# A change to a kernel

A Trainium2 kernel in raw Bass. Each change is traced through the code before it is run; then its result is given, and at the end why.

## The inputs

From the reference program:

~~~python
kernel_name = 'mk_gnn_preln_d2_gnn_r8_95fdd9'
~~~

The reference program's inputs, by name, type and shape:

~~~text
x: float32 [6250, 128]
src: int32 [106250]
dst: int32 [106250]
edge_attr_128: float32 [106250, 128]
L0_gnn_W1: float32 [128, 128]
L0_gnn_b1: float32 [128]
L0_gnn_W2: float32 [128, 128]
L0_gnn_b2: float32 [128]
L1_gnn_W_msg: float32 [256, 128]
L1_gnn_b_msg: float32 [128]
L1_gnn_W_upd: float32 [256, 128]
L1_gnn_b_upd: float32 [128]
L1_gnn_gamma: float32 [128]
L1_gnn_beta: float32 [128]
~~~

## The kernel

This version passes the check below. Parts that the changes do not touch are left out, as marked.

~~~python
import concourse.bass as bass
from concourse import mybir
from contextlib import ExitStack
P = 128
TILES = 8
W = 96
RING = 4
CB = 4
CH = CB * P
HT = 16
PAD_DST = 16384
PAD_LIMIT = 8192
EPS = 1e-5
def gnn_program(nc, x, src, dst, edge, W1, b1, W2, b2, W_msg, b_msg, W_upd, b_upd, gamma, beta, out):
    f32, i32, bf16 = mybir.dt.float32, mybir.dt.int32, mybir.dt.bfloat16
    ALU, ACT, AX = mybir.AluOpType, mybir.ActivationFunctionType, mybir.AxisListType
    N = x.shape[0]
    E = src.shape[0]
    SE = P * TILES
    NS = -(-E // (SE * RING)) * RING
    FULL = E // SE
    LAST = E - FULL * SE
    assert NS == FULL + 1 and LAST > 0 and NS <= P
    BODIES = NS // RING
    NCH = -(-N // CH)
    NB = NCH * CB
    NP = NB * P
    assert NCH >= 5 and NS == 2 * RING * NCH
# ... lines 29 to 39 stand in the diff
            return ctx.enter_context(nc.sbuf_tensor(name, shape, dt))
        def sem(name):
            return ctx.enter_context(nc.semaphore(name))
        w1 = sb("w1", [P, P])
        w2 = sb("w2", [P, P])
        w_node = sb("w_node", [P, 2 * P])
        w_edge = sb("w_edge", [P, P])
        w_mean = sb("w_mean", [P, P])
        b1_col = sb("b1_col", [P, 1])
        b2_bc = sb("b2_bc", [P, P])
        bmsg_bc = sb("bmsg_bc", [P, P])
        bupd_col = sb("bupd_col", [P, 1])
        gamma_bc = sb("gamma_bc", [P, P])
        beta_bc = sb("beta_bc", [P, P])
        ident = sb("ident", [P, P])
        ones = sb("ones", [P, P])
        zeros = sb("zeros", [P, CH])
# ... lines 57 to 63 left out
        eps_col = sb("eps_col", [P, 1])
# ... lines 65 to 75 left out
        x_sb = sb("x_sb", [P, NB, P])
        acc = sb("acc", [P, NP])
        dinv_bc = sb("dinv_bc", [P, NP])
        rc_bc = sb("rc_bc", [P, NP])
        node_u = sb("node_u", [P, NB, P])
        hT_all = node_u[:, :, :].rearrange("p b f -> p (b f)")
        hb_all = dinv_bc[:, :].rearrange("p (b f) -> p b f", f=P)
        count = sb("count", [P, NB])
        dinv = sb("dinv", [P, NB])
# ... lines 85 to 87 left out
        rstd = sb("rstd", [P, NB])
        nmr = sb("nmr", [P, NB])
        acc_bf = acc[:, :].bitcast(bf16)
        iota_hist = acc_bf[:, 0:P * HT].rearrange("p (v t) -> p v t", t=HT)
        oh_lo = acc_bf[:, P * HT:3 * P * HT].rearrange("p (h v t) -> p h v t", h=2, t=HT)
        oh_hi = acc_bf[:, 3 * P * HT:(3 * P + 2 * HI) * HT].rearrange("p (h v t) -> p h v t", h=2, t=HT)
        C = NS * TILES
        assert 4 * C <= NP
        dst_col, hi_i, lo_i = [dinv_bc[:, n * C:(n + 1) * C].bitcast(i32) for n in range(3)]
        hilo = dinv_bc[:, 3 * C:4 * C].bitcast(bf16)
# ... lines 98 to 103 left out
        edgeT = sb("edgeT", [P, 2, CH])
        oh = sb("oh", [P, TILES, W])
        z = sb("z", [P, 2, CH])
        st = sb("st", [P, 2, CH])
        hT = sb("hT", [P, 2, CH])
        y = sb("y", [P, 2, CH])
        stats = sb("stats", [P, 2, CB, 6])
        cmv = sb("cmv", [P, 2, CB, 2])
        cstd = sb("cstd", [P, 2, CB])
        crstd = sb("crstd", [P, 2, CB])
        cnmr = sb("cnmr", [P, 2, CB])
        banks = [ctx.enter_context(nc.psum_tensor(f"bank{i}", [P, 512], f32)) for i in range(8)]
# ... lines 116 to 134 left out
        s_u = sem("s_u")
        s_t1 = sem("s_t1")
        s_stored = sem("s_stored")
        s_selfT = sem("s_selfT")
        s_acc0 = sem("s_acc0")
        s_diag = sem("s_diag")
        s_dbc = sem("s_dbc")
        s_dbcc = sem("s_dbcc")
        s_xb = sem("s_xb")
# ... lines 144 to 149 left out
        s_z = sem("s_z")
        s_zr = sem("s_zr")
        s_zw = sem("s_zw")
        s_t = sem("s_t")
        s_c = {n: sem("s_c_" + n) for n in
               ("z", "tr", "zero", "x2", "bn", "std", "rstd", "h", "hT", "hTc", "hTa", "hw", "t3", "hb")}
# ... lines 156 to 173 left out
        s_own = sem("s_own")
# ... lines 175 to 180 left out
        s_d = {n: sem("s_d_" + n) for n in
               ("z", "mm", "u", "tr", "bn", "std", "rstd", "n", "g", "b", "fin")}
        s_started_act = sem("s_started_act")
        end_banks = [banks[7], banks[0]]
        block = ctx.enter_context(nc.Block())
        def bc_free(ap, n):
# ... lines 187 to 196 stand in the diff
            lags = [lag for lag, _ in steps]
            def turn(t):
                for lag, step in steps:
                    c = t - lag
                    if 0 <= c < NCH:
                        step(c, c, c % 2, c // 2)
            first = max(lags) + 2
            pairs = max(0, (NCH - first - peel) // 2)
            if pairs < 2:
                pairs = 0
            for t in range(first if pairs else NCH + max(lags)):
                turn(t)
            if pairs:
                with eng.Fori(1, pairs + 1) as i:
                    for b in range(2):
                        for lag, step in steps:
                            at = first - 2 + b - lag
                            step(2 * i + at, 2, at % 2, i + at // 2)
                for t in range(first + 2 * pairs, NCH + max(lags)):
                    turn(t)
# ... lines 217 to 251 stand in the diff
        N_BIASES = 6
        def from_psum(b):
            return [banks[b + h][:, :].rearrange("p (j s) -> p s j", s=P)[:, 0:NS, :] for h in range(2)]
        @block.sync
        def _(sp):
            sp.wait_ge(s_pad, 1)
            rows = FULL * SE
            sp.dma_start(dst_rows[0:FULL, :], dst[0:rows].rearrange("(s e) -> s e", e=SE)).then_inc(s_idx[0], 16)
            sp.dma_start(dst_rows[FULL:NS, SE - LAST:SE], dst[rows:E].rearrange("(s e) -> s e", s=1)).then_inc(s_idx[0], 16)
            sp.dma_start(src_rows[0:FULL, :], src[0:rows].rearrange("(s e) -> s e", e=SE)).then_inc(s_idx[1], 16)
            sp.dma_start(src_rows[FULL:NS, :], src[E - SE:E].rearrange("(s e) -> s e", s=1)).then_inc(s_idx[1], 16)
            sp.wait_ge(s_pad, 2)
            sp.dma_start(x_sb[:, 0:XB, :], x[0:XB * P, :].rearrange("(b p) f -> p b f", p=P)).then_inc(s_x, 16)
            sp.dma_start(x_sb[0:XR, XB, :], x[XB * P:N, :]).then_inc(s_x, 16)
            def load_edges(i, u, row, wait):
                if wait:
                    sp.wait_ge(s_eT, 2 * RING * i - 2 * RING + 2 * u + 2)
                sp.dma_start(edges[:, u, :, :].rearrange("p j f -> p (j f)"),
# ... lines 270 to 277 stand in the diff
                load_edges(0, u, slice(u * SE, (u + 1) * SE), False)
            with sp.Fori(1, BODIES - 1) as i:
                for u in range(RING):
                    load_edges(i, u, bass.ds(i * (RING * SE) + u * SE, SE), True)
            i = BODIES - 1
            for u in range(RING):
# ... lines 284 to 290 stand in the diff
            pool.memset(x_sb[:, XB:NB, :], 0.0).then_inc(s_pad, 1)
            pool.iota(iota_i[:, :], pattern=[[1, P]], base=0, channel_multiplier=0).then_inc(s_pool0, 1)
            pool.iota(window_i[:, :], pattern=[[W, NW]], base=0, channel_multiplier=0).then_inc(s_pool0, 1)
            pool.iota(least_i[:, :], pattern=[[0, 1]], base=-CH, channel_multiplier=CH // (2 * RING)).then_inc(s_pool0, 1)
# ... lines 295 to 299 left out
            pool.memset(zeros[:, :], 0.0).then_inc(s_pool0, 1)
            pool.memset(eps_col[:, :], EPS).then_inc(s_pool0, 1)
            next_supertile = counter(pool, s_started_pool)
            def gather_phase(ph):
                def body(i, first, last):
                    for u in range(RING):
# ... lines 306 to 312 stand in the diff
                                out=G[:, u, j, :], out_offset=None, in_=tables[ph % 2],
                                in_offset=bass.IndirectOffsetOnAxis(ap=idx_ring[:, u, j:j + 1], axis=0),
                            ).then_inc(s_g[u], 16)
                gather_loop(pool, body)
            for ph in range(3):
                gather_phase(ph)
        @block.scalar
        def _(act):
            for dram, tile in ((W1, w1[:, :]), (W2, w2[:, :]),
                               (W_msg[0:P, :], w_node[:, 0:P]), (W_upd[0:P, :], w_node[:, P:2 * P]),
                               (W_msg[P:2 * P, :], w_edge[:, :]), (W_upd[P:2 * P, :], w_mean[:, :])):
                act.dma_start(tile, dram).then_inc(s_loads, 16)
            for dram, tile in ((b1, b1_col), (b_upd, bupd_col)):
                act.dma_start(tile[:, :], dram.rearrange("(p o) -> p o", o=1)).then_inc(s_loads, 16)
            for dram, tile in ((b2, b2_bc), (b_msg, bmsg_bc), (gamma, gamma_bc), (beta, beta_bc)):
                act.dma_start(tile[:, :], dram.rearrange("(o f) -> o f", o=1).to_broadcast([P, P])).then_inc(s_loads, 16)
            act.wait_ge(s_idx[1], 32)
            act.activation(src_f, src_rows, ACT.Copy).then_inc(s_srcf, 1)
            act.wait_ge(s_idxT, 2)
            for b, ps in enumerate(from_psum(2)):
                last = act.activation(src_col[:, :, 4 * b:4 * b + 4], ps, ACT.Copy)
# ... lines 334 to 336 left out
            def first_mean(c, n, h, m):
                for k in range(CB):
                    last = act.activation(node_u[:, bass.ds(c * CB + k, 1), :], x_sb[:, bass.ds(c * CB + k, 1), :],
                                          ACT.Copy, scale=-1.0 / P,
                                          accum_out=neg_mean[:, bass.ds(c * CB + k, 1)])
                last.then_inc(s_mean, 1)
            def first_squares(c, n, h, m):
                act.wait_ge(s_mean, c + 1)
                for k in range(CB):
                    last = act.activation(rc_bc[:, bass.ds((c * CB + k) * P, P)], x_sb[:, c * CB + k, :], ACT.Square,
                                          bias=neg_mean[:, bass.ds(c * CB + k, 1)],
                                          accum_out=sq_sum[:, bass.ds(c * CB + k, 1)])
                last.then_inc(s_sq, 1)
            pipeline(act, (0, first_mean), (1, first_squares))
            act.wait_ge(s_sq, NCH)
            act.activation(rstd[:, :], sq_sum[:, :], ACT.Sqrt, scale=1.0 / P, bias=eps_col[:, 0:1]).then_inc(s_std, 1)
            act.wait_ge(s_rstd, 2)
            def first_h(c, n, h, m):
                if n >= 2:
                    act.wait_ge(s_hTp, c - 1)
                for k in range(CB):
                    last = act.activation(z[:, h, k * P:(k + 1) * P], x_sb[:, c * CB + k, :], ACT.Relu,
                                          scale=rstd[:, bass.ds(c * CB + k, 1)], bias=nmr[:, bass.ds(c * CB + k, 1)])
                last.then_inc(s_h, 1)
            def first_hT(c, n, h, m):
                act.wait_ge(s_hTp, c + 1)
                if n >= 2:
                    act.wait_ge(s_hw, c - 1)
# ... lines 365 to 371 stand in the diff
                    act.activation(dinv[:, :], count[:, :], ACT.Sqrt, bias=ones[:, 0:1]).then_inc(s_sdeg, 1)
            pipeline(act, (0, first_h), (1, degree_root), (1, first_hT), (2, first_hw), peel=1)
            def fill_indices(ph, i, u, first):
                if not (ph == 0 and first):
                    act.wait_ge(s_g[u], 16 * TILES * i + 16 * TILES * BODIES * ph)
                act.activation(idx_ring[:, u, :], src_col[:, RING * i + u, :], ACT.Copy).then_inc(s_idxr, 1)
            act.wait_ge(s_srccol, 1)
            for u in range(RING):
                fill_indices(0, 0, u, True)
            def copy_own(c, n, h, m):
# ... lines 382 to 396 stand in the diff
                if not last:
                    fill_indices(ph, i + 1, u, False)
                elif ph < 2:
                    fill_indices(ph + 1, 0, u, True)
            def gcn_phase(ph, *steps):
                def body(i, first, last):
                    for u in range(RING):
# ... lines 404 to 439 stand in the diff
                    n = 2 * RING * i + 2 * u + half
                    act.wait_ge(s_eT, n + 1)
                    if not first:
                        act.wait_ge(s_m, n - 1)
                    act.activation(edgeT[:, half], banks[half][:, :], ACT.Copy).then_inc(s_eTc, 1)
            copy_edges(0, 0, True)
            def message_body(i, first, last):
                for u in range(RING):
                    if not (last and u == RING - 1):
                        copy_edges(i if u < RING - 1 else i + 1, (u + 1) % RING, False)
                    for half in range(2):
                        act.wait_ge(s_msum, 2 * RING * i + 2 * u + half + 1)
# ... lines 452 to 478 stand in the diff
        @block.tensor
        def _(pe):
            pe.wait_ge(s_pool0, 8)
            pe.wait_ge(s_dve0, 1)
            for j in range(TILES):
                last = pe.transpose(banks[j // 4][:, (j % 4) * P:(j % 4) * P + NS],
# ... lines 485 to 488 left out
            for j in range(TILES):
                last = pe.transpose(banks[2 + j // 4][:, (j % 4) * P:(j % 4) * P + NS],
# ... lines 491 to 493 left out
            def hist(g, h, start, stop):
                pe.wait_ge(s_hist, g + 1)
                for t in range(HT):
                    last = pe.matmul(banks[7][:, 0:HI], oh_lo[:, h, :, t], oh_hi[:, h, :, t],
                                     start=start and t == 0, stop=stop and t == HT - 1)
                last.then_inc(s_histmm, 1)
            def first_tr(c, n, h, m):
# ... lines 501 to 505 left out
                for k in range(CB):
                    last = pe.transpose(banks[h][:, k * P:(k + 1) * P], z[:, h, k * P:(k + 1) * P], ident[:, :])
                last.then_inc(s_hTp, 1)
            def first_mm(c, n, h, m):
# ... lines 510 to 512 left out
                if n >= 2:
                    pe.wait_ge(s_u, c - 1)
                for k in range(CB):
                    last = pe.matmul(banks[2 + h][:, k * P:(k + 1) * P], hT[:, h, k * P:(k + 1) * P], w1[:, :],
# ... lines 517 to 520 left out
            with pe.Fori(1, LEAD) as i:
                hist(2 * i, 0, False, False)
                hist(2 * i + 1, 1, False, False)
            def beside(c, n, h, m):
                hist(2 * c + 2 * LEAD, 0, False, False)
                hist(2 * c + 2 * LEAD + 1, 1, False, n == NCH - 1)
                first_tr(c, n, h, m)
            pipeline(pe, (0, beside), (1, first_mm), peel=1)
            def own_rows(c, n, h, m):
                pe.wait_ge(s_own, c + 1)
                if n == 0:
                    pe.wait_ge(s_u, NCH)
                if n >= 2:
                    pe.wait_ge(s_acc0, c - 1)
                for k in range(CB):
                    last = pe.transpose(banks[h][:, k * P:(k + 1) * P], st[:, h, k * P:(k + 1) * P], ident[:, :])
                last.then_inc(s_selfT, 1)
            chunks(pe, own_rows)
            pe.wait_ge(s_span, 1)
            pe.transpose(banks[4][0:1, 0:NS], base_span[:, 0:1], ident[0:NS, 0:NS])
            pe.transpose(banks[4][0:1, P:P + NS], base_span[:, 1:2], ident[0:NS, 0:NS]).then_inc(s_base, 1)
            pe.wait_ge(s_flag, 1)
            pe.matmul(banks[5][0:NS, 0:1], ones[0:1, 0:NS], is_banded[0:1, 0:1], start=True, stop=True).then_inc(s_band, 1)
            pe.wait_ge(s_rel, 1)
            for j in range(TILES):
                last = pe.transpose(banks[4 + j // 4][:, (j % 4) * P:(j % 4) * P + NS],
# ... lines 547 to 549 left out
            def broadcasts(ph):
                def broadcast_rows(c, n, h, m):
                    pe.wait_ge(s_diag, ph * NCH + c + 1)
                    if ph or n >= 2:
                        pe.wait_ge(s_dbcc, ph * NCH + (c - 1 if n >= 2 else 0))
                    pe.matmul(banks[2 + h][:, :], ones[:, :], z[:, h], start=True, stop=True).then_inc(s_dbc, 1)
                chunks(pe, broadcast_rows)
# ... lines 557 to 561 left out
            def sum_supertile(u):
                next_supertile()
                with pe.Fori(0, nwin):
# ... lines 565 to 567 left out
                    for j in range(TILES):
                        last = pe.matmul(banks[6][:, 0:W], G[:, u, j, :], oh[:, j, :], start=j == 0, stop=j == TILES - 1)
                    last.then_inc(s_agg, 1)
            def gcn_phase(ph, *steps):
                def body(i, first, last):
                    for u in range(RING):
# ... lines 574 to 606 stand in the diff
            gcn_phase(1, third_tr, third_hT, third_mm)
            def transpose_edges(i, u, n):
                pe.wait_ge(s_e[u], 16 * i + 16)
                for half in range(2):
                    if n >= 1:
                        pe.wait_ge(s_eTc, 2 * RING * i + 2 * u + half - 1)
                    for k in range(4):
                        last = pe.transpose(banks[half][:, k * P:(k + 1) * P], edges[:, u, 4 * half + k, :], ident[:, :])
                    last.then_inc(s_eT, 1)
            def edge_products(i, u, n):
                for half in range(2):
                    m = 2 * RING * i + 2 * u + half
                    pe.wait_ge(s_eTc, m + 1)
                    if n >= 2:
                        pe.wait_ge(s_msum, m - 3)
                    for k in range(4):
# ... lines 623 to 630 stand in the diff
                for u in range(RING):
                    if not (last and u == RING - 1):
                        nxt = (i if u < RING - 1 else i + 1, (u + 1) % RING)
                        n = u + 1 if first else 9
                        transpose_edges(*nxt, n)
# ... lines 636 to 647 stand in the diff
            gather_loop(pe, message_body, nwin, (end_update, end_tr))
        @block.vector
        def _(dve):
            next_step = counter(dve, s_started_dve)
            dve.wait_ge(s_pool0, 3)
            dve.tensor_copy(iota_hist, bc_free(iota_i[:, :], HT))
# ... lines 654 to 671 left out
            def hist(g, h, wait):
                if wait:
                    dve.wait_ge(s_histmm, g - 1)
                dve.tensor_tensor(oh_lo[:, h], lo_col[:, bass.ds(g * HT, HT)].rearrange("p (o t) -> p o t", o=1).to_broadcast([P, P, HT]),
                                  iota_hist, ALU.is_equal)
                dve.tensor_tensor(oh_hi[:, h], hi_col[:, bass.ds(g * HT, HT)].rearrange("p (o t) -> p o t", o=1).to_broadcast([P, HI, HT]),
                                  iota_hist[:, 0:HI, :], ALU.is_equal).then_inc(s_hist, 1)
            hist(0, 0, False)
            hist(1, 1, False)
            with dve.Fori(1, LEAD) as i:
# ... lines 682 to 684 left out
            dve.reciprocal(rstd[:, :], rstd[:, :]).then_inc(s_rstd, 1)
            dve.wait_ge(s_rstd, 1)
            dve.tensor_tensor(nmr[:, :], neg_mean[:, :], rstd[:, :], ALU.mult).then_inc(s_rstd, 1)
            with dve.Fori(LEAD, GROUPS // 2) as i:
# ... lines 689 to 691 left out
            dve.tensor_copy(count[:, 0:HI], banks[7][:, 0:HI]).then_inc(s_degree, 1)
            dve.wait_ge(s_degree, 1)
            dve.wait_ge(s_sdeg, 1)
            dve.reciprocal(dinv[:, :], dinv[:, :]).then_inc(s_small, 1)
# ... lines 696 to 702 stand in the diff
            dve.tensor_reduce(base_span[:, 0:1], dst_f, AX.X, ALU.min).then_inc(s_red, 1)
            dve.wait_ge(s_srccol, 1)
            dve.scalar_tensor_tensor(src_f, dst_f, float(PAD_LIMIT), dst_f,
                                     ALU.is_lt, ALU.mult).then_inc(s_red, 1)
            dve.wait_ge(s_red, 2)
            dve.tensor_reduce(base_used[:, 0:1], src_f, AX.X, ALU.max).then_inc(s_red, 1)
            dve.tensor_scalar(early[:, :], base_span[:, 0:1], least_f[:, 0:1], float(PAD_LIMIT),
                              ALU.is_lt, ALU.mult).then_inc(s_red, 1)
            dve.wait_ge(s_red, 4)
            dve.tensor_tensor(base_used[:, 0:1], base_used[:, 0:1], early[:, 0:1], ALU.add).then_inc(s_red, 1)
# ... lines 713 to 717 left out
            dve.tensor_reduce(span_max[:, :], banks[4][0:1, P:P + NS], AX.X, ALU.max).then_inc(s_small, 1)
# ... lines 719 to 721 left out
            dve.tensor_scalar(nwin_f[:, :], is_banded[:, :], float(1 - NW), float(NW), ALU.mult, ALU.add).then_inc(s_small, 1)
            dve.tensor_scalar(base_row_f[:, :], banks[4][0:1, 0:NS], is_banded[0:1, 0:1], None, ALU.mult).then_inc(s_small, 1)
# ... lines 724 to 727 left out
            dve.tensor_tensor(base_used[:, :], banks[5][0:NS, 0:1], base_span[:, 0:1], ALU.mult).then_inc(s_red, 1)
# ... lines 729 to 734 left out
            def diagonals(ph, value):
                def diagonal(c, n, h, m):
                    if ph or n >= 2:
                        dve.wait_ge(s_dbc, ph * NCH + (c - 1 if n >= 2 else 0))
                    dve.tensor_tensor(q3(z[:, h]), bc_mid(ident[:, :], CB), bc_free(value[:, bass.ds(c * CB, CB)], P),
# ... lines 740 to 746 stand in the diff
            nwin = dve.value_load(nwin_i[0:1, 0:1], min_val=1, max_val=NW)
            done = dve.alloc_register("windows_dve")
            dve.reg_mov(done, 0)
            def sum_supertile(s):
                base = dve.value_load(base_row[0:1, bass.ds(s, 1)], min_val=0, max_val=N - 1)
                with dve.Fori(0, nwin) as k:
                    dve.reg_add(done, done, 1)
                    d = dve.snap(done)
                    dve.scalar_tensor_tensor(oh[:, :, :], rel_col[:, bass.ds(s, 1), :].rearrange("p s (j o) -> p (s j) o", o=1).to_broadcast([P, TILES, W]),
                                             window_off[:, bass.ds(k, 1)], bc_mid(iota_w[:, :], TILES),
                                             ALU.subtract, ALU.is_equal).then_inc(s_oh, 1)
                    start = nc.s_assert_within(base + k * W, 0, NP - W, skip_runtime_bounds_check_because="base is 0 where k is above 0")
                    dve.wait_ge(s_agg, d)
                    dve.tensor_tensor(acc[:, bass.ds(start, W)], acc[:, bass.ds(start, W)], banks[6][:, 0:W],
                                      ALU.add).then_inc(s_added, 1)
# ... lines 762 to 823 stand in the diff
                    for half in range(2):
                        dve.wait_ge(s_m, 2 * RING * i + 2 * u + half + 1)
# ... lines 826 to 848 stand in the diff
        "L1_gnn_W_msg", "L1_gnn_b_msg", "L1_gnn_W_upd", "L1_gnn_b_upd", "L1_gnn_gamma", "L1_gnn_beta"]
def kernel(**inputs):
    import numpy as _np
# ... lines 852 to 856 left out
    for name in _INS:
        a = _np.ascontiguousarray(inputs[name])
        arrays[f"in_{name}"] = a
        args.append(nc.dram_tensor(f"in_{name}", a.shape, _mybir.dt.from_np(a.dtype), kind="ExternalInput").ap())
    shape = inputs["x"].shape
    args.append(nc.dram_tensor("out_x", tuple(shape), _mybir.dt.float32, kind="ExternalOutput").ap())
# ... lines 863 to 865 left out
~~~

## The check

Each version is built for the chip and then run in the instruction-level simulator with its race detector on. The run must end, and the outputs must be finite and agree with the reference within bounds. A version can fail by a data race, a semaphore race, a deadlock, NaN or inf, wrong values, a read of memory that it has not written, or a refusal by the build. The simulator fills memory that was never written with NaN and refuses most reads of bytes that still belong to an earlier tile.

## Change 1, to the kernel above

~~~diff
--- before.py
+++ after.py
@@ -29,11 +29,14 @@
     XB = N // P
     XR = N - XB * P
     HI = -(-N // P)
+    HALF = (NCH - 2) * CB
+    TAIL = HI - (NCH - 1) * CB
+    UNITS = NCH + 1
     NW = -(-N // W)
     assert NW * W <= NP and N - 1 + W <= NP and N < PAD_LIMIT
     GROUPS = NS * TILES // HT
     assert GROUPS % 2 == 0 and GROUPS >= 6
-    tables = [nc.dram_tensor(f"table{n}", (NP, P), f32, kind="Internal").ap() for n in range(2)]
+    tables = [nc.dram_tensor(f"table{n}", (HI * P, P), f32, kind="Internal").ap() for n in range(2)]
     ctx = ExitStack()
     with ctx:
         def sb(name, shape, dt=f32):
@@ -187,10 +190,14 @@
             return ap.rearrange("p (k o) -> p k o", o=1).to_broadcast([ap.shape[0], ap.shape[1], n])
         def bc_mid(ap, k):
             return ap.rearrange("p (o n) -> p o n", o=1).to_broadcast([ap.shape[0], k, ap.shape[1]])
-        def cols(ap, c):
-            return ap[:, bass.ds(c * CH, CH)]
-        def blk(ap, c):
-            return ap[:, bass.ds(c * CB, CB)]
+        def node_cols(ap, b, blocks):
+            return ap[:, bass.ds(b * P, blocks * P)]
+        def node_blocks(ap, b, blocks):
+            return ap[:, bass.ds(b, blocks)]
+        def chunk_cols(ap, c):
+            return node_cols(ap, c * CB, CB)
+        def chunk_blocks(ap, c):
+            return node_blocks(ap, c * CB, CB)
         def q3(ap):
             return ap.rearrange("p (k f) -> p k f", f=P)
         def pipeline(eng, *steps, peel=0):
@@ -217,35 +224,38 @@
         def chunks(eng, step):
             pipeline(eng, (0, step))
         def gather_loop(eng, body, fast=None, steps=()):
-            def turn(j, first=False, last=False):
-                body(2 * j, first, False)
-                body(2 * j + 1, False, last)
-            turn(0, first=True)
+            def unit(n, b, blocks):
+                for step in steps:
+                    step(n, b, 0, blocks)
+            body(0, True, False)
+            body(1, False, False)
             if steps:
                 with eng.If(fast == 1):
                     with eng.Fori(1, NCH - 1) as j:
-                        turn(j)
-                        for step in steps:
-                            step(j - 1, 0, CB)
+                        body(2 * j, False, False)
+                        body(2 * j + 1, False, False)
+                        unit(j - 1, CB * j - CB, CB)
+                    body(BODIES - 2, False, False)
+                    unit(NCH - 2, HALF, CB // 2)
                 with eng.Else():
-                    with eng.Fori(1, NCH - 1) as j:
-                        turn(j)
+                    with eng.Fori(2, BODIES - 1) as i:
+                        body(i, False, False)
             else:
-                with eng.Fori(1, NCH - 1) as j:
-                    turn(j)
-            turn(NCH - 1, last=True)
+                with eng.Fori(2, BODIES - 1) as i:
+                    body(i, False, False)
+            body(BODIES - 1, False, True)
             if steps:
                 with eng.If(fast != 1):
-                    with eng.Fori(0, NCH - 2) as c:
-                        for step in steps:
-                            step(c, 0, CB)
+                    with eng.Fori(0, NCH - 2) as n:
+                        unit(n, CB * n, CB)
+                    unit(NCH - 2, HALF, CB // 2)
                 for step in steps:
-                    step(NCH - 2, 0, CB)
-                    step(NCH - 1, 1, HI - (NCH - 1) * CB)
+                    step(NCH - 1, HALF + CB // 2, 0, CB // 2)
+                    step(NCH, (NCH - 1) * CB, 1, TAIL)
         def counter(eng, started):
             return lambda: eng.sem_inc(started, 1)
-        def table_chunk(ph, c):
-            return tables[ph % 2][bass.ds(c * CH, CH), :].rearrange("(k p) f -> p k f", p=P)
+        def table_rows(ph, b, blocks):
+            return tables[ph % 2][bass.ds(b * P, blocks * P), :].rearrange("(k p) f -> p k f", p=P)
         LEAD = GROUPS // 2 - NCH
         assert LEAD >= 2
         N_WEIGHTS = 6
@@ -270,8 +280,9 @@
                              edge[row, :].rearrange("(p j) f -> p (j f)", p=P)).then_inc(s_e[u], 16)
             def store_scaled(c, n, h, m):
                 sp.wait_ge(s_t1, c + 1)
-                sp.dma_start(table_chunk(0, c), blk(node_u, c)).then_inc(s_stored, 16)
-            chunks(sp, store_scaled)
+                blocks = TAIL if n == NCH - 1 else CB
+                sp.dma_start(table_rows(0, c * CB, blocks), node_blocks(node_u, c * CB, blocks)).then_inc(s_stored, 16)
+            pipeline(sp, (0, store_scaled), peel=1)
             sp.wait_ge(s_relT, 1)
             sp.wait_ge(s_red, 6)
             for u in range(RING):
@@ -284,7 +295,7 @@
                 s = i * RING + u
                 row = min(s * SE, E - SE)
                 load_edges(i, u, slice(row, row + SE), True)
-            sp.wait_ge(s_stored, 16 * (4 * NCH - 1 + HI - (NCH - 1) * CB))
+            sp.wait_ge(s_stored, 16 * (NCH + 2 * UNITS + NCH + TAIL))
         @block.gpsimd
         def _(pool):
             pool.memset(dst_rows[:, :], PAD_DST).then_inc(s_pad, 1)
@@ -306,7 +317,7 @@
                         if not (ph == 0 and first):
                             pool.wait_ge(s_free, RING * i + (ph * NS + u - RING + 1))
                         pool.wait_ge(s_idxr, RING * i + (ph * NS + u + 1))
-                        pool.wait_ge(s_stored, 16 * NCH * (ph + 1))
+                        pool.wait_ge(s_stored, 16 * (NCH + UNITS * ph))
                         next_supertile()
                         for j in range(TILES):
                             pool.indirect_dma_start(
@@ -365,7 +376,7 @@
                 act.activation(hT[:, h], banks[h][:, :], ACT.Copy).then_inc(s_hTc, 1)
             def first_hw(c, n, h, m):
                 act.wait_ge(s_hw, c + 1)
-                act.activation(blk(node_u, c), q3(banks[2 + h][:, :]), ACT.Copy).then_inc(s_u, 1)
+                act.activation(chunk_blocks(node_u, c), q3(banks[2 + h][:, :]), ACT.Copy).then_inc(s_u, 1)
             def degree_root(c, n, h, m):
                 if n == NCH - 1:
                     act.wait_ge(s_degree, 1)
@@ -382,15 +393,15 @@
                 act.wait_ge(s_t1, c + 1)
                 if n >= 2:
                     act.wait_ge(s_selfT, c - 1)
-                act.activation(q3(st[:, h]), blk(node_u, c), ACT.Copy).then_inc(s_own, 1)
+                act.activation(q3(st[:, h]), chunk_blocks(node_u, c), ACT.Copy).then_inc(s_own, 1)
             def own_rows(c, n, h, m):
                 act.wait_ge(s_selfT, c + 1)
-                act.activation(cols(acc, c), banks[h][:, :], ACT.Copy).then_inc(s_acc0, 1)
+                act.activation(chunk_cols(acc, c), banks[h][:, :], ACT.Copy).then_inc(s_acc0, 1)
             pipeline(act, (0, copy_own), (2, own_rows))
             def broadcasts(ph, rows):
                 def broadcast_rows(c, n, h, m):
                     act.wait_ge(s_dbc, ph * NCH + c + 1)
-                    act.activation(cols(rows, c), banks[2 + h][:, :], ACT.Copy).then_inc(s_dbcc, 1)
+                    act.activation(chunk_cols(rows, c), banks[2 + h][:, :], ACT.Copy).then_inc(s_dbcc, 1)
                 chunks(act, broadcast_rows)
             broadcasts(0, dinv_bc)
             def next_indices(ph, i, u, last):
@@ -404,36 +415,36 @@
                         next_indices(ph, i, u, last)
                 gather_loop(act, body, nwin, steps)
             def store_table(ph, ready):
-                def store(c, h, blocks):
-                    act.wait_ge(ready, c + 1)
+                def store(n, b, h, blocks):
+                    act.wait_ge(ready, n + 1)
                     next_store()
-                    act.dma_start(table_chunk(ph, c), q3(st[:, h])).then_inc(s_stored, 16)
+                    act.dma_start(table_rows(ph, b, blocks), q3(st[:, h, 0:blocks * P])).then_inc(s_stored, 16)
                 return store
             act.wait_ge(s_small, 8)
             nwin = act.value_load(nwin_i[0:1, 0:1], min_val=1, max_val=NW)
             next_store = counter(act, s_started_act)
-            def second_z(c, h, blocks):
-                act.wait_ge(s_z, c + 1)
-                act.activation(z[:, h], z[:, h], ACT.Relu, bias=b1_col[:, 0:1]).then_inc(s_zr, 1)
-            def second_own(c, h, blocks):
-                act.wait_ge(s_selfT, NCH + c + 1)
-                act.activation(cols(acc, c), banks[2 + h][:, :], ACT.Copy).then_inc(s_acc0, 1)
+            def second_z(n, b, h, blocks):
+                act.wait_ge(s_z, n + 1)
+                act.activation(z[:, h, 0:blocks * P], z[:, h, 0:blocks * P], ACT.Relu, bias=b1_col[:, 0:1]).then_inc(s_zr, 1)
+            def second_own(n, b, h, blocks):
+                act.wait_ge(s_selfT, NCH + n + 1)
+                act.activation(node_cols(acc, b, blocks), banks[2 + h][:, 0:blocks * P], ACT.Copy).then_inc(s_acc0, 1)
             gcn_phase(0, second_z, store_table(1, s_t), second_own)
             broadcasts(1, rc_bc)
-            def third_std(c, h, blocks):
-                act.wait_ge(s_c["bn"], 2 * CB * c + 2 * CB)
-                act.activation(cstd[:, h], cmv[:, h, :, 1], ACT.Sqrt, bias=eps_col[:, 0:1]).then_inc(s_c["std"], 1)
-            def third_h(c, h, blocks):
-                act.wait_ge(s_c["rstd"], 2 * c + 2)
-                for k in range(CB):
-                    last = act.activation(y[:, h, k * P:(k + 1) * P], x_sb[:, c * CB + k, :], ACT.Relu,
+            def third_std(n, b, h, blocks):
+                act.wait_ge(s_c["bn"], 2 * b + 2 * blocks)
+                act.activation(cstd[:, h, 0:blocks], cmv[:, h, 0:blocks, 1], ACT.Sqrt, bias=eps_col[:, 0:1]).then_inc(s_c["std"], 1)
+            def third_h(n, b, h, blocks):
+                act.wait_ge(s_c["rstd"], 2 * n + 2)
+                for k in range(blocks):
+                    last = act.activation(y[:, h, k * P:(k + 1) * P], x_sb[:, b + k, :], ACT.Relu,
                                           scale=crstd[:, h, k:k + 1], bias=cnmr[:, h, k:k + 1])
                 last.then_inc(s_c["h"], 1)
-            def third_hT(c, h, blocks):
-                act.wait_ge(s_c["hT"], c + 1)
-                act.activation(hT[:, h], banks[2 + h][:, :], ACT.Copy).then_inc(s_c["hTc"], 1)
-            def third_keep(c, h, blocks):
-                act.activation(cols(hT_all, c), banks[2 + h][:, :], ACT.Copy).then_inc(s_c["hTa"], 1)
+            def third_hT(n, b, h, blocks):
+                act.wait_ge(s_c["hT"], n + 1)
+                act.activation(hT[:, h, 0:blocks * P], banks[2 + h][:, 0:blocks * P], ACT.Copy).then_inc(s_c["hTc"], 1)
+            def third_keep(n, b, h, blocks):
+                act.activation(node_cols(hT_all, b, blocks), banks[2 + h][:, 0:blocks * P], ACT.Copy).then_inc(s_c["hTa"], 1)
             gcn_phase(1, third_std, third_h, third_hT, third_keep, store_table(2, s_c["t3"]))
             def copy_edges(i, u, first):
                 for half in range(2):
@@ -452,27 +463,27 @@
                         act.activation(G[:, u, 4 * half:4 * half + 4, :], G[:, u, 4 * half:4 * half + 4, :],
                                        ACT.Relu).then_inc(s_msg, 1)
                     next_indices(2, i, u, last)
-            def end_update(c, h, blocks):
-                act.wait_ge(s_d["mm"], c + 1)
-                act.activation(hT[:, h], end_banks[h][:, :], ACT.Identity, bias=bupd_col[:, 0:1]).then_inc(s_d["u"], 1)
-            def end_std(c, h, blocks):
-                act.wait_ge(s_d["bn"], 2 * CB * c + 2 * blocks)
+            def end_update(n, b, h, blocks):
+                act.wait_ge(s_d["mm"], n + 1)
+                act.activation(hT[:, h, 0:blocks * P], end_banks[h][:, 0:blocks * P], ACT.Identity, bias=bupd_col[:, 0:1]).then_inc(s_d["u"], 1)
+            def end_std(n, b, h, blocks):
+                act.wait_ge(s_d["bn"], 2 * b + 2 * blocks)
                 act.activation(cstd[:, h, 0:blocks], cmv[:, h, 0:blocks, 1], ACT.Sqrt, bias=eps_col[:, 0:1]).then_inc(s_d["std"], 1)
-            def end_norm(c, h, blocks):
-                act.wait_ge(s_d["rstd"], 2 * c + 2)
+            def end_norm(n, b, h, blocks):
+                act.wait_ge(s_d["rstd"], 2 * n + 2)
                 for k in range(blocks):
                     last = act.activation(st[:, h, k * P:(k + 1) * P], end_banks[h][:, k * P:(k + 1) * P], ACT.Identity,
                                           scale=crstd[:, h, k:k + 1], bias=cnmr[:, h, k:k + 1])
                 last.then_inc(s_d["n"], 1)
-            def store_out(c, h, blocks):
-                act.wait_ge(s_d["fin"], c + 1)
+            def store_out(n, b, h, blocks):
+                act.wait_ge(s_d["fin"], n + 1)
                 next_store()
                 if h == 0:
-                    act.dma_start(out[bass.ds(c * CH, CH), :].rearrange("(k p) f -> p k f", p=P),
-                                  q3(y[:, h])).then_inc(s_stored, 16)
+                    act.dma_start(out[bass.ds(b * P, blocks * P), :].rearrange("(k p) f -> p k f", p=P),
+                                  q3(y[:, h, 0:blocks * P])).then_inc(s_stored, 16)
                 else:
                     for k in range(blocks):
-                        row = c * CH + k * P
+                        row = (b + k) * P
                         n = min(P, N - row)
                         act.dma_start(out[row:row + n, :], y[0:n, h, k * P:(k + 1) * P]).then_inc(s_stored, 16)
             gather_loop(act, message_body, nwin, (end_update, end_std, end_norm, store_out))
@@ -574,33 +585,33 @@
                         pe.wait_ge(s_g[u], 16 * TILES * i + 16 * TILES * (BODIES * ph + 1))
                         sum_supertile(u)
                 gather_loop(pe, body, nwin, steps)
-            def second_mm(c, h, blocks):
-                pe.wait_ge(s_zr, c + 1)
-                for k in range(CB):
+            def second_mm(n, b, h, blocks):
+                pe.wait_ge(s_zr, n + 1)
+                for k in range(blocks):
                     last = pe.matmul(banks[h][:, k * P:(k + 1) * P], z[:, h, k * P:(k + 1) * P], w2[:, :],
                                      start=True, stop=True)
                 last.then_inc(s_zw, 1)
-            def second_own(c, h, blocks):
-                pe.wait_ge(s_t, c + 1)
-                for k in range(CB):
+            def second_own(n, b, h, blocks):
+                pe.wait_ge(s_t, n + 1)
+                for k in range(blocks):
                     last = pe.transpose(banks[2 + h][:, k * P:(k + 1) * P], st[:, h, k * P:(k + 1) * P], ident[:, :])
                 last.then_inc(s_selfT, 1)
             gcn_phase(0, second_mm, second_own)
-            pe.wait_ge(s_acc0, 2 * NCH)
+            pe.wait_ge(s_acc0, NCH + UNITS)
             broadcasts(1)
-            def third_tr(c, h, blocks):
-                pe.wait_ge(s_c["z"], c + 1)
-                for k in range(CB):
+            def third_tr(n, b, h, blocks):
+                pe.wait_ge(s_c["z"], n + 1)
+                for k in range(blocks):
                     last = pe.transpose(banks[h][:, k * P:(k + 1) * P], z[:, h, k * P:(k + 1) * P], ident[:, :])
                 last.then_inc(s_c["tr"], 1)
-            def third_hT(c, h, blocks):
-                pe.wait_ge(s_c["h"], c + 1)
-                for k in range(CB):
+            def third_hT(n, b, h, blocks):
+                pe.wait_ge(s_c["h"], n + 1)
+                for k in range(blocks):
                     last = pe.transpose(banks[2 + h][:, k * P:(k + 1) * P], y[:, h, k * P:(k + 1) * P], ident[:, :])
                 last.then_inc(s_c["hT"], 1)
-            def third_mm(c, h, blocks):
-                pe.wait_ge(s_c["hTc"], c + 1)
-                for k in range(CB):
+            def third_mm(n, b, h, blocks):
+                pe.wait_ge(s_c["hTc"], n + 1)
+                for k in range(blocks):
                     last = pe.matmul(banks[4 + h][:, k * P:(k + 1) * P], hT[:, h, k * P:(k + 1) * P],
                                      w_node[:, 0:P], start=True, stop=True)
                 last.then_inc(s_c["hw"], 1)
@@ -623,8 +634,8 @@
                         last = pe.matmul(banks[2 + 2 * (u % 2) + half][:, k * P:(k + 1) * P],
                                          edgeT[:, half, k * P:(k + 1) * P], w_edge[:, :], start=True, stop=True)
                     last.then_inc(s_m, 1)
-            pe.wait_ge(s_c["t3"], NCH)
-            pe.wait_ge(s_c["hTa"], NCH)
+            pe.wait_ge(s_c["t3"], UNITS)
+            pe.wait_ge(s_c["hTa"], UNITS)
             transpose_edges(0, 0, 0)
             edge_products(0, 0, 0)
             def message_body(i, first, last):
@@ -636,12 +647,12 @@
                         edge_products(*nxt, n)
                     pe.wait_ge(s_msg, 2 * RING * i + 2 * u + 2)
                     sum_supertile(u)
-            def end_update(c, h, blocks):
-                pe.wait_ge(s_d["z"], c + 1)
-                pe.matmul(end_banks[h][:, :], w_node[:, P:2 * P], cols(hT_all, c), start=True, stop=False)
-                pe.matmul(end_banks[h][:, :], w_mean[:, :], z[:, h], start=False, stop=True).then_inc(s_d["mm"], 1)
-            def end_tr(c, h, blocks):
-                pe.wait_ge(s_d["u"], c + 1)
+            def end_update(n, b, h, blocks):
+                pe.wait_ge(s_d["z"], n + 1)
+                pe.matmul(end_banks[h][:, 0:blocks * P], w_node[:, P:2 * P], node_cols(hT_all, b, blocks), start=True, stop=False)
+                pe.matmul(end_banks[h][:, 0:blocks * P], w_mean[:, :], z[:, h, 0:blocks * P], start=False, stop=True).then_inc(s_d["mm"], 1)
+            def end_tr(n, b, h, blocks):
+                pe.wait_ge(s_d["u"], n + 1)
                 for k in range(blocks):
                     last = pe.transpose(end_banks[h][:, k * P:(k + 1) * P], hT[:, h, k * P:(k + 1) * P], ident[:, :])
                 last.then_inc(s_d["tr"], 1)
@@ -696,7 +707,7 @@
             dve.wait_ge(s_small, 1)
             def scale_rows(c, n, h, m):
                 dve.wait_ge(s_u, c + 1)
-                dve.tensor_tensor(blk(node_u, c), blk(node_u, c), bc_free(dinv[:, bass.ds(c * CB, CB)], P),
+                dve.tensor_tensor(chunk_blocks(node_u, c), chunk_blocks(node_u, c), bc_free(dinv[:, bass.ds(c * CB, CB)], P),
                                   ALU.mult).then_inc(s_t1, 1)
             chunks(dve, scale_rows)
             dve.tensor_single_scalar(rcount[:, :], count[:, :], 1.0, ALU.max).then_inc(s_small, 1)
@@ -740,7 +751,7 @@
                                       ALU.mult).then_inc(s_diag, 1)
                 chunks(dve, diagonal)
             def add_b2(c, n, h, m):
-                dve.tensor_tensor(blk(x_sb, c), blk(x_sb, c), bc_mid(b2_bc[:, :], CB), ALU.add).then_inc(s_xb, 1)
+                dve.tensor_tensor(chunk_blocks(x_sb, c), chunk_blocks(x_sb, c), bc_mid(b2_bc[:, :], CB), ALU.add).then_inc(s_xb, 1)
             diagonals(0, dinv)
             dve.wait_ge(s_small, 8)
             dve.wait_ge(s_relcol, 1)
@@ -762,62 +773,62 @@
                     dve.wait_ge(s_added, d)
                 dve.sem_inc(s_free, 1)
             def gcn_phase(ph, *steps):
-                dve.wait_ge(s_acc0, NCH * (ph + 1))
+                dve.wait_ge(s_acc0, NCH + UNITS * ph)
                 def body(i, first, last):
                     for u in range(RING):
                         sum_supertile(RING * i + u)
                 gather_loop(dve, body, nwin, steps)
-            def second_z(c, h, blocks):
-                dve.tensor_tensor(z[:, h], cols(acc, c), cols(dinv_bc, c), ALU.mult).then_inc(s_z, 1)
-            def second_table(c, h, blocks):
-                dve.wait_ge(s_zw, c + 1)
+            def second_z(n, b, h, blocks):
+                dve.tensor_tensor(z[:, h, 0:blocks * P], node_cols(acc, b, blocks), node_cols(dinv_bc, b, blocks), ALU.mult).then_inc(s_z, 1)
+            def second_table(n, b, h, blocks):
+                dve.wait_ge(s_zw, n + 1)
                 if h == 0:
-                    dve.wait_ge(s_stored, 16 * c + 16 * NCH)
-                    dve.wait_ge(s_selfT, c + NCH)
-                dve.tensor_tensor(q3(st[:, h]), q3(banks[h][:, :]), bc_free(dinv[:, bass.ds(c * CB, CB)], P),
+                    dve.wait_ge(s_stored, 16 * n + 16 * NCH)
+                    dve.wait_ge(s_selfT, n + NCH)
+                dve.tensor_tensor(q3(st[:, h, 0:blocks * P]), q3(banks[h][:, 0:blocks * P]), bc_free(dinv[:, bass.ds(b, blocks)], P),
                                   ALU.mult).then_inc(s_t, 1)
             dve.wait_ge(s_dbcc, NCH)
             gcn_phase(0, second_z, second_table)
             diagonals(1, rcount)
             chunks(dve, add_b2)
             dve.wait_ge(s_dbcc, 2 * NCH)
-            def norms(c, sems, rows, h, blocks):
+            def norms(b, sems, rows, h, blocks):
                 next_step()
                 for k in range(blocks):
                     dve.bn_stats(stats[:, h, k, :], rows(k)).then_inc(sems["bn"], 1)
-                dve.wait_ge(sems["bn"], 2 * CB * c + blocks)
+                dve.wait_ge(sems["bn"], 2 * b + blocks)
                 next_step()
                 for k in range(blocks):
                     dve.bn_aggr(cmv[:, h, k, :], stats[:, h, k, :]).then_inc(sems["bn"], 1)
-            def scales(c, sems, h, blocks):
-                dve.wait_ge(sems["std"], c + 1)
+            def scales(n, sems, h, blocks):
+                dve.wait_ge(sems["std"], n + 1)
                 dve.reciprocal(crstd[:, h, 0:blocks], cstd[:, h, 0:blocks]).then_inc(sems["rstd"], 1)
-                dve.wait_ge(sems["rstd"], 2 * c + 1)
+                dve.wait_ge(sems["rstd"], 2 * n + 1)
                 dve.scalar_tensor_tensor(cnmr[:, h, 0:blocks], cmv[:, h, 0:blocks, 0], -1.0, crstd[:, h, 0:blocks],
                                          ALU.mult, ALU.mult).then_inc(sems["rstd"], 1)
-            def third_z(c, h, blocks):
-                dve.tensor_tensor(z[:, h], cols(acc, c), cols(dinv_bc, c), ALU.mult).then_inc(s_c["z"], 1)
-            def third_x2(c, h, blocks):
-                dve.wait_ge(s_c["tr"], c + 1)
-                dve.tensor_tensor(blk(x_sb, c), q3(banks[h][:, :]), blk(x_sb, c), ALU.add).then_inc(s_c["x2"], 1)
-                dve.wait_ge(s_c["x2"], c + 1)
-                norms(c, s_c, lambda k: x_sb[:, c * CB + k, :], h, CB)
-            def third_scales(c, h, blocks):
-                scales(c, s_c, h, CB)
-            def third_kept(c, h, blocks):
-                dve.wait_ge(s_c["h"], c + 1)
-                dve.wait_ge(s_c["z"], c + 1)
+            def third_z(n, b, h, blocks):
+                dve.tensor_tensor(z[:, h, 0:blocks * P], node_cols(acc, b, blocks), node_cols(dinv_bc, b, blocks), ALU.mult).then_inc(s_c["z"], 1)
+            def third_x2(n, b, h, blocks):
+                dve.wait_ge(s_c["tr"], n + 1)
+                dve.tensor_tensor(node_blocks(x_sb, b, blocks), q3(banks[h][:, 0:blocks * P]), node_blocks(x_sb, b, blocks), ALU.add).then_inc(s_c["x2"], 1)
+                dve.wait_ge(s_c["x2"], n + 1)
+                norms(b, s_c, lambda k: x_sb[:, b + k, :], h, blocks)
+            def third_scales(n, b, h, blocks):
+                scales(n, s_c, h, blocks)
+            def third_kept(n, b, h, blocks):
+                dve.wait_ge(s_c["h"], n + 1)
+                dve.wait_ge(s_c["z"], n + 1)
                 next_step()
-                dve.tensor_copy(cols(acc, c), zeros[:, :]).then_inc(s_c["zero"], 1)
-                dve.tensor_tensor(blk(hb_all, c), q3(y[:, h]), bc_mid(beta_bc[:, :], CB), ALU.add).then_inc(s_c["hb"], 1)
-            def third_table(c, h, blocks):
-                dve.wait_ge(s_c["hw"], c + 1)
+                dve.tensor_copy(node_cols(acc, b, blocks), zeros[:, 0:blocks * P]).then_inc(s_c["zero"], 1)
+                dve.tensor_tensor(node_blocks(hb_all, b, blocks), q3(y[:, h, 0:blocks * P]), bc_mid(beta_bc[:, :], blocks), ALU.add).then_inc(s_c["hb"], 1)
+            def third_table(n, b, h, blocks):
+                dve.wait_ge(s_c["hw"], n + 1)
                 if h == 0:
-                    dve.wait_ge(s_stored, 16 * c + 2 * 16 * NCH)
-                dve.tensor_tensor(q3(st[:, h]), q3(banks[4 + h][:, :]), bc_mid(bmsg_bc[:, :], CB),
+                    dve.wait_ge(s_stored, 16 * n + 16 * (NCH + UNITS))
+                dve.tensor_tensor(q3(st[:, h, 0:blocks * P]), q3(banks[4 + h][:, 0:blocks * P]), bc_mid(bmsg_bc[:, :], blocks),
                                   ALU.add).then_inc(s_c["t3"], 1)
             gcn_phase(1, third_z, third_x2, third_scales, third_table, third_kept)
-            dve.wait_ge(s_c["zero"], NCH)
+            dve.wait_ge(s_c["zero"], UNITS)
             def message_body(i, first, last):
                 for u in range(RING):
                     dve.wait_ge(s_g[u], 16 * TILES * i + 16 * TILES * (2 * BODIES + 1))
@@ -826,23 +837,23 @@
                         rows = G[:, u, 4 * half:4 * half + 4, :]
                         dve.tensor_tensor(rows, q3(banks[2 + 2 * (u % 2) + half][:, :]), rows, ALU.add).then_inc(s_msum, 1)
                     sum_supertile(RING * i + u)
-            def end_z(c, h, blocks):
-                dve.tensor_tensor(z[:, h], cols(acc, c), cols(rc_bc, c), ALU.mult).then_inc(s_d["z"], 1)
-            def end_norms(c, h, blocks):
-                dve.wait_ge(s_d["tr"], c + 1)
-                norms(c, s_d, lambda k: end_banks[h][:, k * P:(k + 1) * P], h, blocks)
-            def end_scales(c, h, blocks):
-                scales(c, s_d, h, blocks)
-            def end_rows(c, h, blocks):
+            def end_z(n, b, h, blocks):
+                dve.tensor_tensor(z[:, h, 0:blocks * P], node_cols(acc, b, blocks), node_cols(rc_bc, b, blocks), ALU.mult).then_inc(s_d["z"], 1)
+            def end_norms(n, b, h, blocks):
+                dve.wait_ge(s_d["tr"], n + 1)
+                norms(b, s_d, lambda k: end_banks[h][:, k * P:(k + 1) * P], h, blocks)
+            def end_scales(n, b, h, blocks):
+                scales(n, s_d, h, blocks)
+            def end_rows(n, b, h, blocks):
                 rows, res = [q3(t[:, h, 0:blocks * P]) for t in (st, y)]
-                kept, old = [t[:, bass.ds(c * CB, blocks), :] for t in (hb_all, x_sb)]
-                dve.wait_ge(s_d["n"], c + 1)
+                kept, old = [node_blocks(t, b, blocks) for t in (hb_all, x_sb)]
+                dve.wait_ge(s_d["n"], n + 1)
                 if h == 0:
-                    dve.wait_ge(s_stored, 16 * c + 3 * 16 * NCH)
+                    dve.wait_ge(s_stored, 16 * n + 16 * (NCH + 2 * UNITS))
                 dve.tensor_tensor(rows, rows, bc_mid(gamma_bc[:, :], blocks), ALU.mult).then_inc(s_d["g"], 1)
-                dve.wait_ge(s_d["g"], c + 1)
+                dve.wait_ge(s_d["g"], n + 1)
                 dve.tensor_tensor(res, rows, kept, ALU.add).then_inc(s_d["b"], 1)
-                dve.wait_ge(s_d["b"], c + 1)
+                dve.wait_ge(s_d["b"], n + 1)
                 dve.scalar_tensor_tensor(res, res, 0.0, old, ALU.max, ALU.add).then_inc(s_d["fin"], 1)
             gather_loop(dve, message_body, nwin, (end_z, end_norms, end_scales, end_rows))
 _INS = ["x", "src", "dst", "edge_attr_128", "L0_gnn_W1", "L0_gnn_b1", "L0_gnn_W2", "L0_gnn_b2",
~~~

### Trace

1. The diff, in its order.
 - Constants: `HALF`, `TAIL` and `UNITS = NCH + 1`; the tables shrink from `NP` to `HI * P` rows.
 - Helpers: `cols`/`blk` become `node_cols`/`node_blocks` with a block start and count.
 - `gather_loop`: bodies are regrouped. Chunk NCH-2 is split into two units of 2 blocks; the tail unit has `TAIL` blocks.
 - sp: `store_scaled` stores `TAIL` blocks last and peels one turn; the final `s_stored` total changes.
 - pool: the `s_stored` wait per phase changes.
 - act, pe, dve: steps take `(n, b, h, blocks)`. Touched are, among others, z, st, hT, y, cmv, cstd, crstd, acc, dinv_bc, rc_bc, node_u, x_sb, banks 0 to 5 and 7, and the counts on s_acc0, s_stored, s_selfT, s_c and s_d.

2. Loop coverage. BODIES = NS / RING = 2·NCH. Fast path: bodies 0 and 1, then j = 1..NCH-2 gives 2..2NCH-3, then 2NCH-2, then 2NCH-1. Slow path: 0, 1, `Fori(2, BODIES - 1)` gives 2..2NCH-2, then 2NCH-1. Pool has no steps and takes the same bodies. Each body runs once, in order. Seven bodies are emitted on an engine with steps, where the old loop emitted eight, so code and registers do not grow there.

3. Unit coverage. With NCH = 5: units 0, 1, 2 start at blocks 0, 4, 8 with four each; unit 3 is 12..13; unit 4 is `HALF + CB // 2` = 14..15; unit 5 starts at 16 with `TAIL`. That is 6 = UNITS, contiguous, ending at HI. The fast loop's unit j-1 starts at `CB * j - CB`; the slow loop's at `CB * n` for n = 0..NCH-3. Both agree. TAIL lies in 1..4 because NCH = ceil(N / 512).

4. Is the first half of chunk NCH-2 complete when unit NCH-2 runs? `least_i` is -512 + 64·s for supertile s, and `early` compares each supertile's smallest destination with it. After body 2NCH-2 the next supertile is 8NCH-4, whose least is 512·NCH - 768 = (NCH-2)·512 + 256. That is exactly the first column of block HALF + 2. Windows start at their base, so the last body touches neither columns read by `second_z` nor those rewritten by `second_own` or zeroed by `third_kept`. For unit j-1 in the loop, the next supertile is 8j+8 with least 512·j, the end of chunk j-1. How `is_banded` combines these values is left out; its limit formula is untouched, and the new schedule lands on it exactly.

5. `s_stored`. Phase 0 makes NCH stores, tables 1 and 2 make UNITS each, and the output makes NCH (all h = 0 units) plus TAIL. The sp total is `NCH + 2 * UNITS + NCH + TAIL`, equal. Pool waits for NCH, NCH + UNITS and NCH + 2·UNITS, each a full total. The Trainium skill's DMA page warns that partial counts from DMAs sharing a semaphore are unsafe. In `second_table`, unit n waits for `16 * n + 16 * NCH`, and store n needs `s_t` n+1, issued after that wait; only n phase stores can have contributed, so the value is again a full total. `third_table` and `end_rows` use the bases NCH + UNITS and NCH + 2·UNITS in the same way. The h = 1 unit is last and uses its own half of st and y. Closed.

6. Counts per unit. `norms` adds 2·blocks to "bn"; earlier units total 2·b because units are contiguous. For NCH = 5, unit 4: before it 28 = 2·14, mid wait 30, end wait 32. Unit 5 begins at 32 = 2·16. `third_std` and `end_std` wait for 2·b + 2·blocks, which matches. "rstd" adds two per unit and waits 2n+1 and 2n+2. `s_acc0` gains NCH, then UNITS; pe waits for `NCH + UNITS` and dve for `NCH + UNITS * ph`. `s_selfT` waits NCH + n + 1. "zero", "t3" and "hTa" wait for UNITS. `s_diag` and `s_dbcc` still count NCH chunks, whose loops are unchanged. No count is short.

7. Buffer reuse with h = 0 for both halves. Unit NCH-1 writes z[0] after dve's `second_table(NCH-2)`, which waited on `s_zw` for that unit. st[0] is held by `s_stored` and `s_selfT`. Bank 2 is rewritten after `s_t` n+1, which descends from `s_zr` n+1, an act instruction behind `second_own(n-1)`; the Trainium skill states ScalarE is strict FIFO. In the third phase, y[0] waits for "rstd" 2n+2, which dve raises after `third_kept(n-1)`; bank 4 descends from the same chain behind `third_table(n-1)`. In the end phase, bank 7 is rewritten after `end_z(n)`, which follows `end_rows(n-1)` and its wait on "n". The final pair runs step by step for h = 0, then h = 1, so only halves interleave.

8. Does the message phase's bank 0 collide? Transposed edges use banks 0 and 1, and `end_banks[1]` is bank 0. Only unit NCH has h = 1, after the last body. The extra unit in mid-stream has h = 0 and uses bank 7. Closed.

9. Can the new body-unit-body order deadlock? All three compute engines take unit NCH-2 after body 2NCH-2. Gathers for that body need `s_free` only from earlier sums and indices filled by act's previous body. `fill_indices` of body BODIES-1 sits in act's body BODIES-2, before the unit. Edge prefetch for i+1 also sits inside body i on pe and act. No engine waits on work behind its own unit.

10. Columns beyond HI·P. `second_own` and `third_kept` no longer refresh acc there, yet windows can reach up to NP. The first `own_rows` fills acc over all NCH chunks through `chunk_cols`, so those bytes are written and finite (x_sb's tail is set by `pool.memset(x_sb[:, XB:NB, :], 0.0)`). `end_z` reads only through block HI-1, so stale sums never reach out. hT_all and hb_all beyond HI are likewise unread. Nothing needs the dropped zeroing.

11. Table size. `store_scaled` writes (NCH-1)·CB + TAIL = HI blocks. With peel = 1 its last turn is static: 2 + 2·pairs ≤ NCH-1, and in the loop n is 2, never NCH-1 ≥ 4. Loop chunks reach NCH-2 at most, ending at row (NCH-1)·512 ≤ HI·128. Gather indices come from real src values, below N. No access leaves the table.

12. Shapes and operands. Two-block units give 256 columns; q3, `bc_free` and `bc_mid` all take `blocks`. In `end_update` both matmuls cover the same `0:blocks * P`, so start and accumulate agree within one bank. `store_out` reassigns `n` only after `wait_ge(s_d["fin"], n + 1)`. The h = 0 output rows end at (NCH-1)·512 < N, so whole blocks are legal; the tail trims with `min(P, N - row)`.

13. Weighing: no count, bound or reuse fails. The riskiest new access is unit NCH-2 rewriting half of a chunk of acc while the last body still adds; it is closed by the `least_i` line, whose value for supertile 8NCH-4 equals the end of that half. The forecast is a pass, with residual doubt in the left-out lines.

Verdict before the run: it passes the check (chance of passing: 90 in 100).

### Result

The version passed the check.

## Why change 1 passed

A near version read memory that it had not written, or went out of bounds:

~~~text
RuntimeError: Attempt to read data for sbuf tensor cmv (id: 61) accessed memory that's partially uninitialized
~~~

From that version to this one:

~~~diff
--- before.py
+++ after.py
@@ -434,5 +434,5 @@
             def third_std(n, b, h, blocks):
                 act.wait_ge(s_c["bn"], 2 * b + 2 * blocks)
-                act.activation(cstd[:, h], cmv[:, h, :, 1], ACT.Sqrt, bias=eps_col[:, 0:1]).then_inc(s_c["std"], 1)
+                act.activation(cstd[:, h, 0:blocks], cmv[:, h, 0:blocks, 1], ACT.Sqrt, bias=eps_col[:, 0:1]).then_inc(s_c["std"], 1)
             def third_h(n, b, h, blocks):
                 act.wait_ge(s_c["rstd"], 2 * n + 2)
~~~

The weak point is the tail unit. In `gather_loop` only `step(NCH, (NCH - 1) * CB, 1, TAIL)` uses h = 1.

`third_x2` now calls `norms(b, s_c, lambda k: x_sb[:, b + k, :], h, blocks)`, so `bn_aggr` writes `cmv[:, 1, k, :]` only for k below `TAIL`. In the printed lines nothing earlier in the run writes `cmv`.

`third_std` must therefore read no more than was written: `cmv[:, h, 0:blocks, 1]`. `scales` and `third_h` keep to the same blocks.

The near version differs only there. It read `cmv[:, h, :, 1]`, all CB blocks, and the simulator reported `cmv` as "partially uninitialized". The message names no instruction. The likely one is the h = 1 unit of phase 1, since the first h = 0 unit writes all four blocks and the two-block unit would find old written values there. That reading requires `TAIL` below 4 for the tested input.

Before the change the full read was covered by `norms(c, s_c, lambda k: x_sb[:, c * CB + k, :], h, CB)`, which wrote four blocks in either half.

The deciding rule is the check's: most reads of never-written memory are refused, an activation's read such as this one among them, as the message shows. By the code, the extra `cstd` columns would go unused, so a wrong result on a chip is unlikely; not run.

The trace in hindsight. The forecast was right. One remark, in step 2, is false. Seven bodies for eight is right, but it does not follow that code does not grow on an engine with steps: `gather_loop` now emits the step sets six times where the old loop emitted them four times. Nothing else in the trace rests on that remark.

Steps 3 and 6 carried most of it: contiguous units, 28, 30 and 32 for "bn" at NCH = 5, and the matching waits of `third_std`. Step 6 checked the count on which `third_std` waits, not which elements of `cmv` exist; step 12 tested `blocks` in the helpers, not in the statistics. No step asked whether half 1 of `cmv` is written beyond `TAIL`, the point on which the near version failed.

Step 4 rested on the left-out `is_banded` lines. The pass supports its reading for the tested input only.

To carry over. When a change narrows the writes of a buffer half to a partial last unit, check that each read of that half on other engines is narrowed to the same blocks, even if the extra results are never used.
